# A change to a kernel

A Trainium2 kernel in raw Bass. Each change is traced through the code before it is run; then its result is given, and at the end why.

## The inputs

From the reference program:

~~~python
kernel_name = 'mk_adaln_ffn_d2_seqx_r8_b864f3'
~~~

The reference program's inputs, by name, type and shape:

~~~text
x: float32 [32, 128, 128]
cond_1024: float32 [32, 128]
L0_cond_W_z: float32 [128, 128]
L0_cond_U_z: float32 [128, 128]
L0_cond_C_z: float32 [128, 128]
L0_cond_b_z: float32 [128]
L0_cond_W_r: float32 [128, 128]
L0_cond_U_r: float32 [128, 128]
L0_cond_C_r: float32 [128, 128]
L0_cond_b_r: float32 [128]
L0_cond_W: float32 [128, 128]
L0_cond_U: float32 [128, 128]
L0_cond_C: float32 [128, 128]
L0_cond_b: float32 [128]
L0_ffn_rW: float32 [128, 8]
L0_ffn_rb: float32 [8]
L0_ffn_W1: float32 [8, 128, 512]
L0_ffn_b1: float32 [8, 512]
L0_ffn_W2: float32 [8, 512, 128]
L0_ffn_b2: float32 [8, 128]
L0_ffn_sW1: float32 [2, 128, 512]
L0_ffn_sb1: float32 [2, 512]
L0_ffn_sW2: float32 [2, 512, 128]
L0_ffn_sb2: float32 [2, 128]
L1_cond_Wq1: float32 [128, 128]
L1_cond_bq1: float32 [128]
L1_cond_Wq2: float32 [128, 128]
L1_cond_bq2: float32 [128]
L1_cond_Wk1: float32 [128, 128]
L1_cond_bk1: float32 [128]
L1_cond_Wk2: float32 [128, 128]
L1_cond_bk2: float32 [128]
L1_cond_Wv: float32 [256, 128]
L1_cond_bv: float32 [128]
L1_cond_alpha: float32 []
L1_ffn_wg: float32 [128, 8]
L1_ffn_fc1_w: float32 [8, 512, 128]
L1_ffn_fc1_b: float32 [8, 512]
L1_ffn_fc2_w: float32 [8, 512, 128]
L1_ffn_fc2_b: float32 [8, 128]
L1_ffn_ln_gamma: float32 [128]
L1_ffn_ln_beta: float32 [128]
~~~

## The kernel

This version passes the check below. Parts that the changes do not touch are left out, as marked.

~~~python
from contextlib import ExitStack
import numpy as np
import concourse.bass as bass
from concourse import mybir
F32 = mybir.dt.float32
F32R = mybir.dt.float32r
U32 = mybir.dt.uint32
ALU = mybir.AluOpType
ACT = mybir.ActivationFunctionType
AX = mybir.AxisListType
P = 128
B, T = 32, 128
N = B * T
H = 512
HB = H // P
# ... lines 16 to 19 left out
STEPS = 8
CH = STEPS * B
NCH = N // CH
UNITS = NE0 * HB
CT = CH // P
# ... lines 25 to 46 left out
def unit_at(i, par, s, behind):
    v = s - LAG - behind
    c, cpar, u = (i - 1, 1 - par, v) if v >= 0 else (i - 2, par, v + UNITS)
# ... lines 50 to 69 left out
def build(nc, d, out):
    with ExitStack() as ctx:
        def sb(name, shape, dt=F32):
            return ctx.enter_context(nc.sbuf_tensor(name, shape, dt))
        def sem(name):
            return ctx.enter_context(nc.semaphore(name))
        bank = [ctx.enter_context(nc.psum_tensor(f"bank{i}", [P, 512], F32)) for i in range(8)]
        w_dram = nc.dram_tensor("w_dram", (E, CH), F32, kind="Internal").ap()
# ... lines 78 to 108 left out
        def dispatch(gp, last_slot, g, par, before):
            gp.wait_ge(hs_ready, (g + 1) * 16)
            gp.wait_ge(pos_ready, g + 1)
            gp.tensor_tensor(touched[:, par:par + 1], iota8[:, 0:1], iota8[:, 0:1], ALU.add).then_inc(touch, 1)
            for j in range(GRP):
                if j == GRP // 2 and not (isinstance(g, int) and g == NG - 1):
                    atleast(gp, sent_rows[1 - par], 16 * GRP * TOPK * before)
                    gp.wait_ge(hid_kept, (g + 2) * 16)
                    gp.tensor_tensor(touched[:, 2:3], iota8[:, 0:1], iota8[:, 0:1], ALU.add).then_inc(hs_free, 1)
                for q in range(TOPK):
                    k = j * TOPK + q
                    gp.indirect_dma_start(out=slots, out_offset=bass.IndirectOffsetOnAxis(ap=posi[par][:, k:k + 1], axis=0),
                                          in_=hs[par][:, j * ROWW:(j + 1) * ROWW], in_offset=None,
                                          bounds_check=last_slot, oob_is_err=False).then_inc(sent_rows[par], 16)
        phase_scan(nc, d, locals())
        phase_attention(nc, d, locals())
        phase_experts(nc, d, locals())
        phase_norm(nc, d, locals(), out)
def load_expert_weights(sp, d, raw, wts_in, e):
    q = e % 2
    sp.dma_start(raw[q][:, 0:H].rearrange("p (m n) -> p m n", m=HB), d["L1_ffn_fc1_w"][e].rearrange("(m p) n -> p m n", p=P)).then_inc(wts_in[q], 16)
    sp.dma_start(raw[q][:, H:2 * H].rearrange("p (m n) -> p m n", m=HB), d["L1_ffn_fc2_w"][e].rearrange("(m p) n -> p m n", p=P)).then_inc(wts_in[q], 16)
def mm3(pe, out, a_hi, a_lo, b_hi, b_lo, start, stop):
    pe.matmul(out, a_hi, b_hi, start=start, stop=False, skip_group_check=True)
    pe.matmul(out, a_hi, b_lo, start=False, stop=False, skip_group_check=True)
    return pe.matmul(out, a_lo, b_hi, start=False, stop=stop, skip_group_check=True)
def phase_scan(nc, d, m):
    bank, ident, identr, vecs, vecT = m["bank"], m["ident"], m["identr"], m["vecs"], m["vecT"]
    condT, xT, x1T, wide, w_hi, w_lo, raw = (m[k] for k in ("condT", "xT", "x1T", "wide", "w_hi", "w_lo", "raw"))
    iota8, zt, g_f, g_hi, g_lo, alphaT = (m[k] for k in ("iota8", "zt", "g_f", "g_hi", "g_lo", "alphaT"))
    w_dram, slots, results = m["w_dram"], m["slots"], m["results"]
    alph, s1, a1, e1, a1_pe, a1_dve = (m[k] for k in ("alph", "s1", "a1", "e1", "a1_pe", "a1_dve"))
    wb = wide[:, 0:E * CH]
    BF16 = mybir.dt.bfloat16
    with ExitStack() as ctx:
        def sb(name, shape, dt=F32):
            return ctx.enter_context(nc.sbuf_tensor(name, shape, dt))
        def sem(name):
            return ctx.enter_context(nc.semaphore(name))
        xrows = sb("xrows", [P, CH])
        condr = sb("condr", [B + 3, P])
        bcol = sb("bcol", [P, 3])
        wx = sb("wx", [P, 3 * P])
# ... lines 152 to 161 stand in the diff
        vb_lo = sb("vb_lo", [P, 3 * B], F32R)
        x_hi = sb("x_hi", [P, CH], F32R)
        x_lo = sb("x_lo", [P, CH], F32R)
        h = [sb(f"h{i}", [P, CH]) for i in range(2)]
        h_hi = [sb(f"h_hi{i}", [P, CH], F32R) for i in range(2)]
        h_lo = [sb(f"h_lo{i}", [P, CH], F32R) for i in range(2)]
        tzr = sb("tzr", [P, 2 * B])
        rh = sb("rh", [P, B])
        z = sb("z", [P, B])
        kept = sb("kept", [P, B])
        hh = sb("hh", [P, B])
        zhh = sb("zhh", [P, B])
        acc = sb("acc", [P, CH])
        tmp = [sb(f"tmp{i}", [P, CH]) for i in range(2)]
        sbias = sb("sbias", [P, 1])
        rw = sb("rw", [P, E])
        rbb = sb("rbb", [P, E])
        lg = sb("lg", [P, CT * E])
        mx = sb("mx", [P, CT * 8])
        ix = sb("ix", [P, CT * 8], U32)
        ixf = sb("ixf", [P, CT * 2])
        lgmax = sb("lgmax", [P, 1])
        dlt = sb("dlt", [P, CT])
        th = sb("th", [P, CT])
        p0 = sb("p0", [P, CT])
        p1 = sb("p1", [P, CT])
        oh0 = sb("oh0", [P, CT * E])
        oh1 = sb("oh1", [P, CT * E])
        wt = sb("wt", [P, CT * E])
        wT = sb("wT", [E, CH])
        wq1 = sb("wq1", [P, P])
        wk1 = sb("wk1", [P, P])
        bq1 = sb("bq1", [B, P])
        bk1 = sb("bk1", [B, P])
        q1 = sb("q1", [B, P])
        k1 = sb("k1", [B, P])
        scan_in = sem("scan_in"); small_in = sem("small_in"); x_in = sem("x_in"); w_in = [sem(f"w_in{e}") for e in range(NE0)]
        a1_in = sem("a1_in")
        zeroed = sem("zeroed")
        ident_ready = sem("ident_ready"); setup_pe = sem("setup_pe"); setup_dve = sem("setup_dve")
        vec_pe = sem("vec_pe"); vec_step = sem("vec_step")
# ... lines 203 to 211 stand in the diff
        gate_acc = sem("gate_acc"); gate_step = sem("gate_step"); gate_tanh = sem("gate_tanh"); wT_acc = sem("wT_acc")
        wT_ready = sem("wT_ready"); w_out = sem("w_out"); wb_ready = sem("wb_ready")
        zr_bank, hh_bank = bank[0], bank[1]
        gate_bank = bank[7]
        xt_cols = gate_bank[:, CH:2 * CH]
        x1T_tb = x1T[:].rearrange("p (b t) -> p t b", b=B)
        GSTEPS = 10 + 2 * CT
        def half(a, k):
            return a[:, k * CH:(k + 1) * CH]
        def w1_out(cpar, u):
            return half(bank[2 + (u + cpar) % 3], 0)
        def y_out(cpar, k):
            return half(bank[5 + (cpar + k) % 2], 0)
        LO_POOL, HI_DVE = (1, 3), (0,)
        def gf(u):
            return half(g_f[u % 2], u // 2 % 2)
        def ghi(u):
            return half(g_hi[u % 4], u // 4 % 2)
        def glo(u):
            return half(g_lo[u % 4], u // 4 % 2)
        def on_pool(u):
            return u % 4 in LO_POOL
        def on_dve(u):
            return not on_pool(u)
        def hi_on_dve(u):
            return u % 8 in HI_DVE
        def units_up_to(mine, c, u):
            return sum(map(mine, range(UNITS))) * c + sum(map(mine, range(u + 1)))
        def lo_wait(eng, c, u, back=0):
            mine, done = (on_pool, lo_pool) if on_pool(u) else (on_dve, lo_dve)
            atleast(eng, done, units_up_to(mine, c, u) - sum(map(mine, range(back))))
        def loaded(e):
            if e < 4:
                return wide[:, e * 2 * H:(e + 1) * 2 * H]
            return x1T[:, (e - 4) * 2 * H:(e - 3) * 2 * H] if e < 8 else raw[e - 8][:]
        SPLIT_AT = {1: (0, 0), 2: (0, 1), 4: (2, 0), 5: (2, 1), 7: (4, 0), 8: (4, 1), 10: (6, 0), 11: (6, 1), 14: (8, 0), 15: (8, 1)}
        def w1(part, e, hb):
            return part[:, e * 2 * H + hb * P:e * 2 * H + (hb + 1) * P]
        def w2(part, e, hb):
            return part[:, e * 2 * H + H + hb * P:e * 2 * H + H + (hb + 1) * P]
        with nc.Block() as block:
            @block.sync
            def _(sp):
# ... lines 255 to 282 left out
                def body(i, par, nslots):
# ... lines 284 to 286 left out
                    if nslots == UNITS and within(i - 1, NCH - 1):
# ... lines 288 to 293 left out
                        sp.dma_start(wb, w_dram.rearrange("e n -> (e n)").rearrange("(a n) -> a n", a=1).broadcast_to([P, E * CH])).then_inc(wb_ready, 16)
# ... lines 295 to 311 left out
            def _(gp):
# ... lines 313 to 317 left out
                for e in range(1, NE0, 2):
# ... lines 319 to 322 left out
                    gp.tensor_tensor(w_lo[:, o], loaded(e), w_hi[:, o], ALU.subtract).then_inc(w_lo_pool, 1)
# ... lines 324 to 326 left out
                def body(i, par, nslots):
                    for s in range(nslots):
                        at = unit_at(i, par, s, 1)
                        if at and on_pool(at[2]):
# ... lines 331 to 333 left out
                            gp.tensor_tensor(glo(u), gf(u), ghi(u), ALU.subtract).then_inc(lo_pool, 1)
                        at = unit_at(i, par, s, BEHIND + 2)
# ... lines 336 to 342 left out
            def _(pe):
                def turn_x(n):
                    pe.wait_ge(x_in, 16 * CT * (n + 1))
                    atleast(pe, x_kept, n)
                    atleast(pe, wT_ready, n - 1)
                    for k in range(CT):
                        t = pe.transpose(xt_cols[:, k * P:(k + 1) * P], xrows[:, k * P:(k + 1) * P], ident[:])
                    t.then_inc(xt_acc, 1)
                def prefill(n, q):
                    if q == 0:
                        atleast(pe, x_split, 2 * n + 2)
                    if q < 2:
                        dst = zr_bank[:].rearrange("p (s c) -> p s c", s=STEPS)[:, :, q * B:(q + 1) * B]
                    else:
                        dst = half(hh_bank, 0).rearrange("p (s c) -> p s c", s=STEPS)
                    mm3(pe, dst, wx_hi[:, q * P:(q + 1) * P], wx_lo[:, q * P:(q + 1) * P],
                        x_hi[:].rearrange("p (s b) -> p s b", b=B), x_lo[:].rearrange("p (s b) -> p s b", b=B), q != 1, False)
                    for v in (vb_hi, vb_lo):
                        r = v[:, q * B:(q + 1) * B].unsqueeze(1).broadcast_to([P, STEPS, B])
                        t = pe.matmul(dst, identr[:], r, start=False, stop=False, skip_group_check=True)
                    t.then_inc(prefilled, 1)
                pe.wait_ge(ident_ready, 2)
                turn_x(0)
                pe.wait_ge(scan_in, NSCAN)
                pe.wait_ge(x_split, 2)
                pe.transpose(gate_bank[:, 0:B + 3], condr[:], ident[0:B + 3, 0:B + 3]).then_inc(setup_pe, 1)
                pe.wait_ge(setup_dve, 2)
                for g in range(3):
                    t = pe.matmul(bank[4][:, g * B:(g + 1) * B], cv[:, g * P:(g + 1) * P], condT[:], start=(g == 0), stop=(g == 2), skip_group_check=True)
                t.then_inc(setup_pe, 1)
                pe.wait_ge(setup_dve, SETUP_DVE)
                for q in range(2):
                    prefill(0, q)
                def vectors():
                    pe.wait_ge(small_in, NSMALL)
                    pe.transpose(gate_bank[:, 0:NVEC], vecs[0:NVEC, :], ident[0:NVEC, 0:NVEC]).then_inc(vec_pe, 1)
                def a1_products():
                    pe.wait_ge(a1_in, 80)
                    pe.matmul(bank[5][0:B, 0:P], condT[:], wq1[:], start=True, stop=True, skip_group_check=True)
                    pe.matmul(bank[5][0:B, P:2 * P], condT[:], wk1[:], start=False, stop=True, skip_group_check=True).then_inc(a1_pe, 1)
                def scan_part(i, par, p):
# ... lines 384 to 396 stand in the diff
                def first_layer(c, cpar, u):
                    e, hb = u // HB, u % HB
                    if u == 0:
                        pe.wait_ge(h_split, 2 * (c + 1))
                    if isinstance(c, int) and c == 0 and hb == 0:
                        if e % 2:
                            pe.wait_ge(w_lo_pool, e // 2 + 1)
                        else:
                            pe.wait_ge(w_lo_dve, e + 2)
                    atleast(pe, gelu_done, 2 * (UNITS * c + u - (1 if cpar == 0 and u < 2 else 2)))
                    mm3(pe, w1_out(cpar, u), w1(w_hi, e, hb), w1(w_lo, e, hb), h_hi[cpar][:], h_lo[cpar][:], True, True).then_inc(w1_done, 1)
                def second_layer(c, cpar, u):
                    e, hb = u // HB, u % HB
                    k, first, last = group_of(u)
                    if first:
                        atleast(pe, y_read, NGRP * c + k - 1)
                    lo_wait(pe, c, u)
                    mm3(pe, y_out(cpar, k), w2(w_hi, e, hb), w2(w_lo, e, hb), ghi(u), glo(u), first, last).then_inc(w2_done, 1)
                def gates(c, cpar):
                    pe.wait_ge(h_ready, STEPS * (c + 1) + 1)
                    atleast(pe, wT_ready, c)
                    atleast(pe, x_kept, min(c + 2, NCH) if isinstance(c, int) else c + 2)
                    for k in range(CT):
                        t = pe.matmul(gate_bank[:, k * E:(k + 1) * E], h[cpar][:, k * P:(k + 1) * P], rw[:], start=(k == 0), stop=(k == CT - 1), skip_group_check=True)
                    t.then_inc(gate_acc, 1)
                def body(i, par, nslots):
                    scan, more, ffn = within(i, NCH - 1), within(i, NCH - 2), within(i - 1, NCH - 1)
                    for s in range(nslots):
                        if scan and s in PART_OF_SLOT:
                            scan_part(i, par, PART_OF_SLOT[s])
                        if isinstance(i, int) and i == 0 and s == 5:
                            vectors()
                        if isinstance(i, int) and i == 0 and s == 10:
                            a1_products()
                        if scan and s == 0:
                            prefill(i, 2)
                        if more and s == part_slot(2 * STEPS - 1):
                            for q in range(2):
                                prefill(i + 1, q)
                        at = unit_at(i, par, s, 0)
                        if at:
                            first_layer(*at)
                        at = unit_at(i, par, s, BEHIND)
                        if at:
                            second_layer(*at)
                        if ffn and s == 1:
                            gates(i - 1, 1 - par)
                        if ffn and s == 7:
                            pe.wait_ge(gate_step, GSTEPS * i)
                            for k in range(CT):
                                t = pe.transpose(gate_bank[0:E, k * P:(k + 1) * P], wt[:, k * E:(k + 1) * E], ident[:])
                            t.then_inc(wT_acc, 1)
                        if more and s == 14:
                            turn_x(i + 1)
                bodies(pe, body)
            @block.scalar
            def _(act):
                for dst, src in (
                    (cv[:, 0:P], d["L0_cond_C_z"]), (cv[:, P:2 * P], d["L0_cond_C_r"]), (cv[:, 2 * P:3 * P], d["L0_cond_C"]),
                    (uh[:, 0:P], d["L0_cond_U_z"]), (uh[:, P:2 * P], d["L0_cond_U_r"]), (uh[:, 2 * P:3 * P], d["L0_cond_U"]),
                ):
                    act.dma_start(dst, src).then_inc(scan_in, 16)
                for dst, src in (
                    (vecs[R_BK2:R_BK2 + 1, :], d["L1_cond_bk2"].rearrange("(a p) -> a p", a=1)),
                    (vecs[R_FB1:R_FB1 + 32, :], d["L1_ffn_fc1_b"].rearrange("s (m p) -> (s m) p", p=P)),
                    (vecs[R_FB2:R_FB2 + 8, :], d["L1_ffn_fc2_b"]),
                    (rw[:], d["L0_ffn_rW"]),
                    (rbb[:], d["L0_ffn_rb"].rearrange("(a p) -> a p", a=1).broadcast_to([P, E])),
                ):
                    act.dma_start(dst, src).then_inc(small_in, 16)
                act.wait_ge(ident_ready, 3)
                act.activation(th[:, 0:1], iota8[:, 0:1], ACT.Gelu).then_inc(gate_tanh, 1)
                for dst, src in (
                    (wq1[:], d["L1_cond_Wq1"]), (wk1[:], d["L1_cond_Wk1"]),
                    (bq1[:], d["L1_cond_bq1"].rearrange("(a p) -> a p", a=1).broadcast_to([B, P])),
                    (bk1[:], d["L1_cond_bk1"].rearrange("(a p) -> a p", a=1).broadcast_to([B, P])),
                    (alph[:], d["L1_cond_alpha"].rearrange("(a p) -> a p", a=1).broadcast_to([B, 1])),
                ):
                    act.dma_start(dst, src).then_inc(a1_in, 16)
                def keep_x(n):
                    act.wait_ge(x_split, 2 * n + 2)
                    act.activation(xT[:, bass.ds(n * CH, CH)], xt_cols, ACT.Identity, bias=sbias[:]).then_inc(x_kept, 1)
                def scan_part(i, par, p):
# ... lines 480 to 487 stand in the diff
                def split_weights(p):
                    e, k = SPLIT_AT[p]
                    act.wait_ge(w_in[e], 32)
                    act.activation(w_hi[:, (2 * e + k) * H:(2 * e + k + 1) * H], loaded(e)[:, k * H:(k + 1) * H], ACT.Copy).then_inc(w_hi_act, 1)
                def gelu(c, cpar, u):
                    act.wait_ge(w1_done, UNITS * c + u + 1)
                    lo_wait(act, c, u, 4)
                    atleast(act, w2_done, UNITS * c + u - 7)
                    bias = vecT[:, R_SB1 + u:R_SB1 + u + 1]
                    act.activation(gf(u), w1_out(cpar, u), ACT.Gelu, bias=bias).then_inc(gelu_done, 2 if hi_on_dve(u) else 1)
                    if not hi_on_dve(u):
                        act.activation(ghi(u), w1_out(cpar, u), ACT.Gelu, bias=bias).then_inc(gelu_done, 1)
                def body(i, par, nslots):
                    scan, more, ffn = within(i, NCH - 1), within(i, NCH - 2), within(i - 1, NCH - 1)
                    for s in range(nslots):
                        if scan and s in PART_OF_SLOT:
                            scan_part(i, par, PART_OF_SLOT[s])
                            if isinstance(i, int) and i == 0 and PART_OF_SLOT[s] in SPLIT_AT:
                                split_weights(PART_OF_SLOT[s])
                        if isinstance(i, int) and i == 0 and s == 10:
                            act.wait_ge(vec_step, 3)
                            keep_x(0)
                        at = unit_at(i, par, s, 1)
                        if at:
                            gelu(*at)
                        if ffn and s == 4:
                            act.wait_ge(gate_step, GSTEPS * (i - 1) + 2 + CT)
                            act.activation(th[:], dlt[:], ACT.Tanh, scale=0.5).then_inc(gate_tanh, 1)
                        if more and s == 17:
                            keep_x(i + 1)
                        if ffn and s == 12:
                            act.wait_ge(wT_acc, i)
                            atleast(act, y_read, NGRP * (i - 1))
                            act.activation(wT[:], gate_bank[0:E, 0:CH], ACT.Copy).then_inc(wT_ready, 1)
                bodies(act, body)
            @block.vector
            def _(dve):
                def split_x(n):
                    dve.wait_ge(xt_acc, n + 1)
                    atleast(dve, prefilled, 3 * n)
                    dve.tensor_copy(x_hi[:], xt_cols).then_inc(x_split, 1)
# ... lines 529 to 557 stand in the diff
                    dve.tensor_copy(vecT[:], gate_bank[:, 0:NVEC]).then_inc(vec_step, 1)
                    dve.wait_ge(vec_step, 1)
                    dve.tensor_tensor(sbias[:], vecT[:, R_SB2:R_SB2 + 1], vecT[:, R_SB2 + 1:R_SB2 + 2], ALU.add).then_inc(vec_step, 1)
                    dve.wait_ge(vec_step, 2)
                    dve.tensor_scalar(sbias[:], sbias[:], 0.5, None, ALU.mult).then_inc(vec_step, 1)
                def a1_scores():
                    dve.wait_ge(a1_pe, 1)
                    dve.tensor_tensor(q1[:], bank[5][0:B, 0:P], bq1[:], ALU.add).then_inc(a1_dve, 1)
                    dve.tensor_tensor(k1[:], bank[5][0:B, P:2 * P], bk1[:], ALU.add).then_inc(a1_dve, 1)
                    dve.wait_ge(a1_dve, 2)
                    dve.tensor_tensor_reduce(out=e1[:], in0=q1[:], in1=k1[:], scale=1.0, scalar=0.0, op0=ALU.mult, op1=ALU.add,
                                             accum_out=s1[:, 0:1]).then_inc(a1_dve, 1)
                    dve.wait_ge(a1_dve, 3)
                    dve.tensor_scalar(a1[:], s1[:, 0:1].broadcast_to([B, P]), SCALE, None, ALU.mult).then_inc(a1_dve, 1)
                    dve.wait_ge(a1_dve, 4)
                    dve.tensor_reduce(s1[:, 1:2], a1[:], AX.X, ALU.max, negate=True).then_inc(a1_dve, 1)
                def scan_part(i, par, p):
                    t = p // 2
# ... lines 576 to 583 stand in the diff
                    else:
                        dve.wait_ge(hh_tanh, n)
                        dve.tensor_tensor(zhh[:], z[:], hh[:], ALU.mult).then_inc(zhh_ready, 1)
# ... lines 587 to 601 stand in the diff
                    o = slice((2 * e + k) * H, (2 * e + k + 1) * H)
                    dve.tensor_tensor(w_lo[:, o], loaded(e)[:, k * H:(k + 1) * H], w_hi[:, o], ALU.subtract).then_inc(w_lo_dve, 1)
                def low_part(c, cpar, u):
                    dve.wait_ge(gelu_done, 2 * (UNITS * c + u + 1))
                    atleast(dve, w2_done, UNITS * c + u - 7)
                    if hi_on_dve(u):
                        dve.tensor_copy(ghi(u), gf(u)).then_inc(hi_dve, 1)
                        dve.wait_ge(hi_dve, units_up_to(hi_on_dve, c, u))
                    dve.tensor_tensor(glo(u), gf(u), ghi(u), ALU.subtract).then_inc(lo_dve, 1)
                def combine(c, cpar, k):
                    last = NSH * HB + k * HB
                    dve.wait_ge(w2_done, UNITS * c + last)
                    y = y_out(cpar, k)
                    if k == 0:
                        atleast(dve, x1_ready, c)
                        dve.wait_ge(x_kept, c + 1)
                        dve.scalar_tensor_tensor(out=acc[:], in0=y, scalar=0.5, in1=xT[:, bass.ds(c * CH, CH)], op0=ALU.mult, op1=ALU.add).then_inc(y_read, 1)
                        return
                    if k == 1:
                        dve.wait_ge(wb_ready, 16 * (c + 1))
                    if k == 2:
                        atleast(dve, x1_ready, c)
                    else:
                        atleast(dve, acc_added, (E - 1) * c + max(k - 2, 0))
                    dve.scalar_tensor_tensor(out=tmp[k % 2][:], in0=y, scalar=vecT[:, R_B2 + k - 1:R_B2 + k], in1=wb[:, (k - 1) * CH:k * CH],
                                             op0=ALU.add, op1=ALU.mult).then_inc(y_read, 1)
                    if k == E:
                        dve.wait_ge(y_read, NGRP * (c + 1))
                        dve.wait_ge(acc_added, (E - 1) * (c + 1))
                        dve.tensor_tensor(x1T_tb[:, bass.ds(c * STEPS, STEPS), :], acc[:].rearrange("p (t b) -> p t b", b=B),
                                          tmp[k % 2][:].rearrange("p (t b) -> p t b", b=B), ALU.add).then_inc(x1_ready, 1)
                def v3(a, w):
                    return a[:].rearrange("p (k e) -> p k e", e=w)
                def gate_a(c):
                    n = GSTEPS * c
                    dve.wait_ge(gate_acc, c + 1)
                    dve.tensor_tensor(v3(lg, E), gate_bank[:, 0:CT * E].rearrange("p (k e) -> p k e", e=E),
                                      rbb[:].unsqueeze(1).broadcast_to([P, CT, E]), ALU.add).then_inc(gate_step, 1)
                    dve.wait_ge(gate_step, n + 1)
# ... lines 641 to 644 left out
                    dve.tensor_tensor(dlt[:].unsqueeze(2), v3(mx, 8)[:, :, 0:1], v3(mx, 8)[:, :, 1:2], ALU.subtract).then_inc(gate_step, 1)
# ... lines 646 to 654 left out
                    dve.wait_ge(gate_step, n + 3)
                    io = iota8[:].unsqueeze(1).broadcast_to([P, CT, E])
                    for q, oh in enumerate((oh0, oh1)):
                        dve.tensor_tensor(v3(oh, E), io, v3(ixf, 2)[:, :, q:q + 1].broadcast_to([P, CT, E]), ALU.is_equal).then_inc(gate_step, 1)
                    dve.wait_ge(gate_step, n + 7)
                    for oh, p in ((oh0, p0), (oh1, p1)):
                        dve.tensor_tensor(v3(oh, E), v3(oh, E), p[:].unsqueeze(2).broadcast_to([P, CT, E]), ALU.mult).then_inc(gate_step, 1)
                    dve.wait_ge(gate_step, n + 9)
                    dve.tensor_tensor(wt[:], oh0[:], oh1[:], ALU.add).then_inc(gate_step, 1)
                def split_h(c, cpar):
                    dve.wait_ge(h_ready, STEPS * (c + 1) + 1)
                    dve.tensor_copy(h_hi[cpar][:], h[cpar][:]).then_inc(h_split, 1)
                    dve.wait_ge(h_split, 2 * c + 1)
                    dve.tensor_tensor(h_lo[cpar][:], h[cpar][:], h_hi[cpar][:], ALU.subtract).then_inc(h_split, 1)
                def body(i, par, nslots):
                    scan, more, ffn = within(i, NCH - 1), within(i, NCH - 2), within(i - 1, NCH - 1)
                    for s in range(nslots):
                        if scan and s in PART_OF_SLOT:
                            scan_part(i, par, PART_OF_SLOT[s])
                            if isinstance(i, int) and i == 0 and PART_OF_SLOT[s] in SPLIT_AT:
                                split_weights(PART_OF_SLOT[s])
                        if isinstance(i, int) and i == 0 and s == 5:
                            vectors()
                        if isinstance(i, int) and i == 0 and s == 12:
                            a1_scores()
                        if ffn and s == 0:
                            split_h(i - 1, 1 - par)
                        at = unit_at(i, par, s, 1)
                        if at and not on_pool(at[2]):
                            low_part(*at)
                        if ffn and s == 3:
                            gate_a(i - 1)
                        if ffn and s == 5:
                            gate_b(i - 1)
                        if more and s == 15:
                            split_x(i + 1)
                        at = unit_at(i, par, s, BEHIND + 1)
                        if at and group_of(at[2])[2]:
# ... lines 693 to 699 stand in the diff
    condT, xT, x1T, wide, alphaT, iota8 = (m[k] for k in ("condT", "xT", "x1T", "wide", "alphaT", "iota8"))
    w_hi, w_lo, raw, slots = m["w_hi"], m["w_lo"], m["raw"], m["slots"]
    gates_all, firsts, firsts_u = m["gates_all"], m["firsts"], m["firsts_u"]
    alph, s1, a1, e1, a1_pe, a1_dve, a1_act, wv1, bvc, wg, att_in = (m[k] for k in ("alph", "s1", "a1", "e1", "a1_pe", "a1_dve", "a1_act", "wv1", "bvc", "wg", "att_in"))
    hs, dispatch, hs_ready, hs_free, pos_ready, posi, hid_kept, wts_in = (m[k] for k in ("hs", "dispatch", "hs_ready", "hs_free", "pos_ready", "posi", "hid_kept", "wts_in"))
    x1rows, hid = xT, wide
    hid3 = hid[:].rearrange("p (b c) -> p b c", c=ROWW)
    GT = GRP * P
    TE = TOPK * E
    ME = GRP * TE
    BF16 = mybir.dt.bfloat16
    with ExitStack() as ctx:
        def sb(name, shape, dt=F32):
            return ctx.enter_context(nc.sbuf_tensor(name, shape, dt))
        def sem(name):
            return ctx.enter_context(nc.semaphore(name))
        cvT = sb("cvT", [P, B])
        lowtri = sb("lowtri", [P, P])
        lowtri_b = sb("lowtri_b", [P, P], BF16)
        ones_b = sb("ones_b", [P, P], BF16)
        xg = sb("xg", [P, GT])
        xg_hi = sb("xg_hi", [P, GT], F32R)
        xg_lo = sb("xg_lo", [P, GT], F32R)
        qT = sb("qT", [P, GT])
        kT = sb("kT", [P, GT])
        vT = sb("vT", [P, GT])
        v = [sb(f"v{i}", [P, GT]) for i in range(2)]
        smax = sb("smax", [P, GRP])
        nsmax = sb("nsmax", [P, GRP])
        pr = sb("pr", [P, GT])
        rs = sb("rs", [P, GRP])
        rinv = sb("rinv", [P, GRP])
        am = sb("am", [P, GT])
        amT = sb("amT", [P, GT])
        hg = sb("hg", [P, GT])
        hT = sb("hT", [P, GT])
        lmax = sb("lmax", [P, GRP]); lsh = sb("lsh", [P, GRP * E]); lex = sb("lex", [P, GRP * E])
        lsum = sb("lsum", [P, GRP]); lrec = sb("lrec", [P, GRP]); sc = sb("sc", [P, GRP * E]); first_sc = sb("first_sc", [P, 1])
# ... lines 738 to 776 left out
        with nc.Block() as block:
            @block.sync
            def _(sp):
                sp.dma_start(xg[:], x1T[:, NX * GT:(NX + 1) * GT]).then_inc(x_in, 16)
                def turn(i, par, load):
# ... lines 782 to 791 left out
                    sp.dma_start(hs[1 - par][:], hid[:, bass.ds(b * GRP * ROWW, GRP * ROWW)]).then_inc(hs_ready, 16)
# ... lines 793 to 819 left out
            def _(pe):
# ... lines 821 to 831 left out
                def turn(i, par, project, soften, attend, route):
                    a, b, r = i + 1, i - 1, i - 2
                    if soften:
# ... lines 835 to 837 left out
                        for j in range(GRP):
                            t = pe.matmul(bs[:, jcols(j)], qT[:, jcols(j)], kT[:, jcols(j)], start=(j == 0), stop=True, skip_group_check=True)
                        t.then_inc(s_acc, 1)
                    if route:
                        pe.wait_ge(hidT_ready, r + 1)
                        for j in range(GRP):
                            t = pe.matmul(bm[:, jcols(j, E)], hT[:, jcols(j)], wg[:], start=(j == 0), stop=True, skip_group_check=True)
# ... lines 845 to 867 left out
                    if attend:
                        pe.wait_ge(aT_ready, b + 1)
                        pe.wait_ge(v_ready, b + 1)
                        for j in range(GRP):
                            t = pe.matmul(bh[:, jcols(j)], amT[:, jcols(j)], v[1 - par][:, jcols(j)], start=(j == 0), stop=True, skip_group_check=True)
# ... lines 873 to 884 left out
                    if route:
# ... lines 886 to 889 left out
                        pe.matmul(cum, lowtri_b[:], mask[:], start=True, stop=False, skip_group_check=True)
                        for j in range(GRP - 1):
                            later = cum[:, (j + 1) * TE:ME].rearrange("p (k c) -> p k c", c=TE)
                            pe.matmul(later, ones_b[:], mask[:, jcols(j, TE)].unsqueeze(1).broadcast_to([P, GRP - 1 - j, TE]),
                                      start=False, stop=False, skip_group_check=True)
                        for j in range(GRP):
                            t = pe.matmul(bk[:, ME:ME + TE], ones_b[:], mask[:, jcols(j, TE)], start=False, stop=(j == GRP - 1), skip_group_check=True)
# ... lines 897 to 899 left out
            def _(act):
                act.activation(e1[:], a1[:], ACT.Exp, bias=s1[:, 1:2], accum_out=s1[:, 2:3]).then_inc(a1_act, 1)
                def turn(i, par, project, soften, attend, route):
# ... lines 903 to 910 left out
                    if soften:
                        act.wait_ge(smax_ready, (i + 1) * 2)
                        atleast(act, a_ready, GRP * i)
                        for j in range(GRP):
                            c = slice(j * P, (j + 1) * P)
                            act.activation(pr[:, c], bs[:, c], ACT.Exp, bias=nsmax[:, j:j + 1], scale=SCALE, accum_out=rs[:, j:j + 1]).then_inc(p_ready, 1)
# ... lines 917 to 932 left out
                    if project:
                        act.wait_ge(vt_acc, a + 1)
                        atleast(act, hid_acc, i)
                        act.activation(v[1 - par][:], br[:], ACT.Copy).then_inc(v_ready, 1)
                pipeline(act, turn)
            @block.vector
            def _(dve):
# ... lines 940 to 949 left out
                dve.tensor_tensor(w_lo[:, 0:3 * P], raw[0][:, 0:3 * P], w_hi[:, 0:3 * P], ALU.subtract).then_inc(w_conv, 1)
# ... lines 951 to 962 left out
                def split(g):
# ... lines 964 to 967 left out
                    dve.tensor_tensor(xg_lo[:], x_cols(g), xg_hi[:], ALU.subtract).then_inc(x_ready, 1)
                def turn(i, par, project, soften, attend, route):
# ... lines 970 to 984 left out
                    if route:
# ... lines 986 to 988 left out
                        k = did(dve.tensor_tensor(v3(lsh, E), lg, lmax[:].unsqueeze(2).broadcast_to([P, GRP, E]), ALU.subtract))
# ... lines 990 to 1020 left out
                    if soften:
# ... lines 1022 to 1025 left out
                        for j in range(GRP):
                            js = slice(j * P, (j + 1) * P)
                            dve.tensor_scalar(am[:, js], pr[:, js], rinv[:, j:j + 1], alphaT[:, bass.ds(i * GRP + j, 1)], ALU.mult, ALU.subtract).then_inc(a_ready, 1)
# ... lines 1029 to 1042 left out
                    if route:
# ... lines 1044 to 1051 left out
                        dve.tensor_tensor(posi[par][:], pos[:], over[:], ALU.add).then_inc(pos_ready, 1)
# ... lines 1053 to 1083 left out
def phase_experts(nc, d, m):
    bank, ident, vecT = m["bank"], m["ident"], m["vecT"]
# ... lines 1086 to 1093 left out
    UN = [(s, hb) for s in range(3) for hb in range(HB)]
    NU = len(UN)
    NY = len(NCK)
    with ExitStack() as ctx:
        def sb(name, shape, dt=F32):
            return ctx.enter_context(nc.sbuf_tensor(name, shape, dt))
        def sem(name):
            return ctx.enter_context(nc.semaphore(name))
# ... lines 1102 to 1137 left out
        with nc.Block() as block:
            @block.sync
            def _(sp):
# ... lines 1141 to 1143 left out
                for par in range(2):
                    sp.wait_ge(sent_rows[par], 16 * TOPK * B // 2)
# ... lines 1146 to 1184 left out
            def _(pe):
# ... lines 1186 to 1202 left out
                def first(e, q, u):
                    s, hb = UN[u]
                    c0, w = NCK[s]
                    if hb == 0:
# ... lines 1207 to 1210 left out
                    a = slice(WB[q] + hb * P, WB[q] + (hb + 1) * P)
                    b_ = slice(XB[q] + c0, XB[q] + c0 + w)
                    mm3(pe, hbank[u % 3][:, 0:w], w_hi[:, a], w_lo[:, a], w_hi[:, b_], w_lo[:, b_], True, True).then_inc(h1_done, 1)
                def second_(e, q, u):
                    s, hb = UN[u]
# ... lines 1216 to 1218 left out
                    if hb == 0:
                        atleast(pe, yT_ready, NY * e + s - 1)
                    atleast(pe, lo_done, NU * e + u + 1)
                    a = slice(WB[q] + H + hb * P, WB[q] + H + (hb + 1) * P)
                    mm3(pe, ybank[(q + s) % 2][:, 0:w], w_hi[:, a], w_lo[:, a], g_hi[u % 4][:, 0:w], g_lo[u % 4][:, 0:w], hb == 0, hb == HB - 1).then_inc(y_done, 1)
# ... lines 1224 to 1253 left out
            def _(act):
# ... lines 1255 to 1263 left out
                def turn(e, q, pair, more):
                    for u in range(NU):
                        s, hb = UN[u]
# ... lines 1267 to 1272 left out
                        b_ = b1c[q][:, hb:hb + 1]
# ... lines 1274 to 1285 left out
            def _(dve):
# ... lines 1287 to 1300 left out
                def columns(e, q, k):
# ... lines 1302 to 1307 left out
                    dve.tensor_tensor(w_lo[:, o], xbank[k % 2][:, 0:nt * P], w_hi[:, o], ALU.subtract).then_inc(xe_ready, 1)
                def fc1(e, q):
                    atleast(dve, fc1_ready, 2 * e + 1)
                    dve.tensor_tensor(w_lo[:, WB[q]:WB[q] + H], xbank[1][:], w_hi[:, WB[q]:WB[q] + H], ALU.subtract).then_inc(fc1_ready, 1)
                def fc2(e, q, half):
# ... lines 1313 to 1316 left out
                    dve.tensor_tensor(w_lo[:, WB[q] + H:WB[q] + 2 * H], raw[q][:, H:2 * H], w_hi[:, WB[q] + H:WB[q] + 2 * H], ALU.subtract).then_inc(fc2_ready, 1)
# ... lines 1318 to 1322 left out
                def turn(e, q, pair, more):
                    for u in range(NU):
# ... lines 1325 to 1327 left out
                        dve.tensor_tensor(g_lo[u % 4][:, 0:w], g_f[u % 2][:, 0:w], g_hi[u % 4][:, 0:w], ALU.subtract).then_inc(lo_done, 1)
# ... lines 1329 to 1359 left out
def phase_norm(nc, d, m, out):
# ... lines 1361 to 1363 left out
    with ExitStack() as ctx:
        def sb(name, shape, dt=F32):
            return ctx.enter_context(nc.sbuf_tensor(name, shape, dt))
        def sem(name):
            return ctx.enter_context(nc.semaphore(name))
# ... lines 1369 to 1389 left out
        with nc.Block() as block:
# ... lines 1391 to 1401 left out
            def _(act):
                def weigh(g):
                    act.wait_ge(y_in[g % YB], 32 * (g // YB + 1))
                    for j in range(GRP):
                        k = TOPK * (g * GRP + j)
                        act.activation(yb[0][g % YB][:, cols(j)], yb[0][g % YB][:, cols(j)], ACT.Copy, scale=gates_all[:, k:k + 1]).then_inc(weighted, 1)
# ... lines 1408 to 1411 left out
                def normalize(g):
                    act.wait_ge(shift_step, 2 * (g + 1))
                    atleast(act, scaled, 2 * (g - 1))
                    for j in range(GRP):
                        act.activation(nrm[g % 2][:, cols(j)], res[g % 3][:, cols(j)], ACT.Identity,
                                       bias=shift[g % 2][:, j:j + 1], scale=rstd[g % 2][:, j:j + 1]).then_inc(nrm_ready, 1)
# ... lines 1418 to 1505 left out
~~~

## The check

Each version is built for the chip and then run in the instruction-level simulator with its race detector on. The run must end, and the outputs must be finite and agree with the reference within bounds. A version can fail by a data race, a semaphore race, a deadlock, NaN or inf, wrong values, a read of memory that it has not written, or a refusal by the build. The simulator fills memory that was never written with NaN and refuses most reads of bytes that still belong to an earlier tile.

## Change 1, to the kernel above

~~~diff
--- before.py
+++ after.py
@@ -152,10 +152,6 @@
         wx_hi = sb("wx_hi", [P, 3 * P], F32R)
         wx_lo = sb("wx_lo", [P, 3 * P], F32R)
         uh = sb("uh", [P, 3 * P])
-        ub = [sb(f"ub{i}", [P, 2 * P], BF16) for i in range(3)]
-        urest = sb("urest", [P, 2 * P])
-        hb_ = [sb(f"hb{i}", [P, B], BF16) for i in range(3)]
-        hrest = sb("hrest", [P, B])
         cv = sb("cv", [P, 3 * P])
         vb = sb("vb", [P, 3 * B])
         vb_hi = sb("vb_hi", [P, 3 * B], F32R)
@@ -203,9 +199,9 @@
         w_hi_pool = sem("w_hi_pool"); w_lo_pool = sem("w_lo_pool"); w_hi_act = sem("w_hi_act"); w_lo_dve = sem("w_lo_dve")
         zt_ready = sem("zt_ready");
         xt_acc = sem("xt_acc"); x_kept = sem("x_kept"); x_split = sem("x_split"); prefilled = sem("prefilled")
-        zr_acc = sem("zr_acc"); zr_tanh = sem("zr_tanh"); rh_ready = sem("rh_ready"); z_ready = sem("z_ready")
+        r_acc = sem("r_acc"); r_tanh = sem("r_tanh"); z_acc = sem("z_acc"); z_tanh = sem("z_tanh"); rh_ready = sem("rh_ready"); z_ready = sem("z_ready")
         kept_ready = sem("kept_ready"); hh_acc = sem("hh_acc"); hh_tanh = sem("hh_tanh"); zhh_ready = sem("zhh_ready")
-        h_ready = sem("h_ready"); hparts = sem("hparts"); hrest_ready = sem("hrest_ready")
+        h_ready = sem("h_ready")
         h_split = sem("h_split"); w1_done = sem("w1_done"); gelu_done = sem("gelu_done")
         lo_dve = sem("lo_dve"); hi_dve = sem("hi_dve"); lo_pool = sem("lo_pool")
         w2_done = sem("w2_done"); y_read = sem("y_read"); acc_added = sem("acc_added"); x1_ready = sem("x1_ready")
@@ -384,13 +380,11 @@
                     t = p // 2
                     n = STEPS * i + t + 1
                     zr = zr_bank[:, t * 2 * B:(t + 1) * 2 * B]
+                    hp = h[par][:, (t - 1) * B:t * B] if t else h[1 - par][:, CH - B:CH]
                     if p % 2 == 0:
-                        for k in range(3):
-                            pe.wait_ge(hparts, 3 * n - 2 + k)
-                            for q in (1, 0):
-                                for j in range(3 - k):
-                                    mm = pe.matmul(zr[:, q * B:(q + 1) * B], ub[j][:, q * P:(q + 1) * P], hb_[k][:], start=False, stop=False, skip_group_check=True)
-                        mm.then_inc(zr_acc, 1)
+                        pe.wait_ge(h_ready, n)
+                        pe.matmul(zr[:, B:2 * B], uh[:, P:2 * P], hp, start=False, stop=False, skip_group_check=True).then_inc(r_acc, 1)
+                        pe.matmul(zr[:, 0:B], uh[:, 0:P], hp, start=False, stop=False, skip_group_check=True).then_inc(z_acc, 1)
                     else:
                         pe.wait_ge(rh_ready, n)
                         pe.matmul(hh_bank[:, t * B:(t + 1) * B], uh[:, 2 * P:3 * P], rh[:], start=False, stop=False, skip_group_check=True).then_inc(hh_acc, 1)
@@ -480,8 +474,10 @@
                     t = p // 2
                     n = STEPS * i + t + 1
                     if p % 2 == 0:
-                        act.wait_ge(zr_acc, n)
-                        act.activation(tzr[:], zr_bank[:, t * 2 * B:(t + 1) * 2 * B], ACT.Tanh, scale=0.5).then_inc(zr_tanh, 1)
+                        act.wait_ge(r_acc, n)
+                        act.activation(tzr[:, B:2 * B], zr_bank[:, t * 2 * B + B:(t + 1) * 2 * B], ACT.Tanh, scale=0.5).then_inc(r_tanh, 1)
+                        act.wait_ge(z_acc, n)
+                        act.activation(tzr[:, 0:B], zr_bank[:, t * 2 * B:t * 2 * B + B], ACT.Tanh, scale=0.5).then_inc(z_tanh, 1)
                     else:
                         act.wait_ge(hh_acc, n)
                         act.activation(hh[:], hh_bank[:, t * B:(t + 1) * B], ACT.Tanh).then_inc(hh_tanh, 1)
@@ -529,29 +525,22 @@
                     dve.wait_ge(x_split, 2 * n + 1)
                     dve.tensor_tensor(x_lo[:], xt_cols, x_hi[:], ALU.subtract).then_inc(x_split, 1)
                 dve.memset(h[1][:, CH - B:CH], 0.0).then_inc(h_ready, 1)
-                for k in range(3):
-                    dve.memset(hb_[k][:], 0.0).then_inc(hparts, 1)
                 split_x(0)
                 dve.wait_ge(setup_pe, 1)
                 dve.tensor_copy(condT[:], gate_bank[:, 0:B]).then_inc(setup_dve, 1)
                 dve.tensor_copy(bcol[:], gate_bank[:, B:B + 3]).then_inc(setup_dve, 1)
                 dve.tensor_scalar(uh[:, 2 * P:3 * P], uh[:, 2 * P:3 * P], 0.5, None, ALU.mult).then_inc(setup_dve, 1)
                 dve.tensor_copy(wx_hi[:], wx[:]).then_inc(setup_dve, 1)
-                dve.tensor_copy(ub[0][:], uh[:, 0:2 * P]).then_inc(setup_dve, 1)
                 dve.wait_ge(ident_ready, 3)
                 dve.tensor_copy(identr[:], ident[:]).then_inc(setup_dve, 1)
-                dve.wait_ge(setup_dve, 6)
+                dve.wait_ge(setup_dve, 5)
                 dve.tensor_tensor(wx_lo[:], wx[:], wx_hi[:], ALU.subtract).then_inc(setup_dve, 1)
-                dve.tensor_tensor(urest[:], uh[:, 0:2 * P], ub[0][:], ALU.subtract).then_inc(setup_dve, 1)
-                dve.wait_ge(setup_dve, 8)
-                dve.tensor_copy(ub[1][:], urest[:]).then_inc(setup_dve, 1)
                 dve.wait_ge(setup_pe, 2)
                 for g in range(3):
                     dve.tensor_scalar(vb[:, g * B:(g + 1) * B], bank[4][:, g * B:(g + 1) * B], bcol[:, g:g + 1], None, ALU.add).then_inc(setup_dve, 1)
-                dve.wait_ge(setup_dve, 12)
-                dve.tensor_tensor(ub[2][:], urest[:], ub[1][:], ALU.subtract).then_inc(setup_dve, 1)
+                dve.wait_ge(setup_dve, 9)
                 dve.tensor_copy(vb_hi[:], vb[:]).then_inc(setup_dve, 1)
-                dve.wait_ge(setup_dve, 14)
+                dve.wait_ge(setup_dve, 10)
                 dve.tensor_tensor(vb_lo[:], vb[:], vb_hi[:], ALU.subtract).then_inc(setup_dve, 1)
                 def vectors():
                     dve.wait_ge(vec_pe, 1)
@@ -576,8 +565,9 @@
                     n = STEPS * i + t + 1
                     hp = h[par][:, (t - 1) * B:t * B] if t else h[1 - par][:, CH - B:CH]
                     if p % 2 == 0:
-                        dve.wait_ge(zr_tanh, n)
+                        dve.wait_ge(r_tanh, n)
                         dve.scalar_tensor_tensor(out=rh[:], in0=tzr[:, B:2 * B], scalar=1.0, in1=hp, op0=ALU.add, op1=ALU.mult).then_inc(rh_ready, 1)
+                        dve.wait_ge(z_tanh, n)
                         dve.tensor_scalar(z[:], tzr[:, 0:B], 0.5, 0.5, ALU.mult, ALU.add).then_inc(z_ready, 1)
                         dve.wait_ge(z_ready, n)
                         dve.scalar_tensor_tensor(out=kept[:], in0=z[:], scalar=-1.0, in1=hp, op0=ALU.add, op1=ALU.mult).then_inc(kept_ready, 1)
@@ -587,15 +577,7 @@
                         dve.wait_ge(zhh_ready, n)
                         dve.wait_ge(kept_ready, n)
                         hn = h[par][:, t * B:(t + 1) * B]
-                        dve.tensor_tensor(hb_[0][:], zhh[:], kept[:], ALU.subtract).then_inc(hparts, 1)
                         dve.tensor_tensor(hn, zhh[:], kept[:], ALU.subtract).then_inc(h_ready, 1)
-                        dve.wait_ge(hparts, 3 * n + 1)
-                        dve.wait_ge(h_ready, n + 1)
-                        dve.tensor_tensor(hb_[1][:], hn, hb_[0][:], ALU.subtract).then_inc(hparts, 1)
-                        dve.tensor_tensor(hrest[:], hn, hb_[0][:], ALU.subtract).then_inc(hrest_ready, 1)
-                        dve.wait_ge(hparts, 3 * n + 2)
-                        dve.wait_ge(hrest_ready, n)
-                        dve.tensor_tensor(hb_[2][:], hrest[:], hb_[1][:], ALU.subtract).then_inc(hparts, 1)
                 def split_weights(p):
                     e, k = SPLIT_AT[p]
                     dve.wait_ge(w_hi_act, e + k + 1)
@@ -693,7 +675,7 @@
                             combine(at[0], at[1], group_of(at[2])[0])
                 bodies(dve, body)
 NSCAN, NSMALL = 13 * 16, 10 * 16
-SETUP_DVE = 15
+SETUP_DVE = 11
 A1_DVE = 7
 def phase_attention(nc, d, m):
     bank, ident, identr, vecT = m["bank"], m["ident"], m["identr"], m["vecT"]
~~~

### Trace

1. The diff, hunk by hunk.
 - SBUF buffers `ub`, `urest`, `hb_`, `hrest` go.
 - Semaphores `zr_acc`, `zr_tanh`, `hparts`, `hrest_ready` go; `r_acc`, `r_tanh`, `z_acc`, `z_tanh` come.
 - PE `scan_part`, even p: the 12 bf16 matmuls become two fp32 matmuls into `zr_bank` (bank 0), r columns first, then z columns, each with its own increment.
 - ACT `scan_part`: one Tanh over 2*B columns becomes two over B columns, behind `r_acc` and `z_acc`.
 - DVE setup: the memsets of `hb_` and the making of `ub` go; wait values on `setup_dve` shrink.
 - DVE even p: `rh` waits on `r_tanh`, `z` on `z_tanh`.
 - DVE odd p: the bf16 parts of h go, with their waits on `hparts`, `h_ready` and `hrest_ready`.
 - `SETUP_DVE` goes from 15 to 11.

2. Setup count. Increments of `setup_dve` in order: condT 1, bcol 2, uh 3, wx_hi 4, identr 5; `wait_ge(setup_dve, 5)` covers wx_hi. Then wx_lo 6, three vb 7 to 9; the wait for 9 covers vb. vb_hi 10, a wait for 10, vb_lo 11. PE waits for `SETUP_DVE` = 11 before `prefill(0, q)`. The counts agree exactly.

3. Are the new operands legal and written? `uh[:, P:2 * P]` and `uh[:, 0:P]` are F32, loaded by ACT's DMAs on `scan_in`, and PE waits for `NSCAN`. `hp` is F32, in the same form as `rh[:]` in the hh matmul. For i=0, t=0, `hp` is `h[1][:, CH - B:CH]`, zeroed by the memset that raises `h_ready` to 1; n = 1 and PE waits for 1. For i=0, t=7, n = 8, the eighth increment came from t=6. For i=1, t=0, n = 9, `hp = h[0][:, 224:256]`, written by the ninth. Every read is of written bytes.

4. Does the loss of DVE's `wait_ge(h_ready, n + 1)` expose its own read of `hp` at the next step? The `rh` instruction waits for `r_tanh` n, which follows ACT's wait on `r_acc` n, which follows PE's wait on `h_ready` n. The write of h has completed by then. This chain also puts the reads of `zhh` and `kept` before their next writes. The suspicion closes.

5. Reuse of `tzr`, `rh` and `z`. ACT overwrites r columns of `tzr` at n+1 only after `r_acc` n+1, hence after `h_ready` n+1. That increment follows `zhh` and `kept` of step n, and so `z_ready` n and the reading of z columns. The r columns were read by the instruction that raised `rh_ready` n, which PE's hh matmul waits for on the path to `hh_tanh`. PE's read of `rh` is finished before `hh_acc` n. Those SBUF hazards are ordered.

6. Now bank 0 within one even part. At n = 1, PE waits for `h_ready` 1 and issues the matmul to `zr[:, B:2 * B]`, columns 32 to 63, with `r_acc` to 1. With no wait between, it issues the matmul to `zr[:, 0:B]`, columns 0 to 31, with `z_acc` to 1. ACT does `wait_ge(r_acc, 1)` and reads `zr_bank[:, 32:64]`. What holds that read away from the z matmul's write? `wait_ge(z_acc, n)` stands after the first activation, so it protects only the second. PE has no wait on `r_tanh` before the z matmul.

7. Do disjoint columns save it? `zr_bank` is `bank[0]`, one [P, 512] fp32 tensor: 2 KiB per partition, a single bank, and both accesses span all 128 partitions. The Trainium skill's page on PSUM says that a TensorE write and a ScalarE read on the same bank and quadrant at once raise `PSUM_COLLISION`, disjoint columns included, and that the guard has to be by bank. In-order completion of matmuls on PE puts r before z, which leaves exactly the window between `r_acc` and `z_acc`. Before the change, the single increment sat on the last of the 12 matmuls, so no PE write to the bank was outstanding when ACT read.

8. Is the overlap tied to one trip? At t=3, n = 4, columns are 224 to 255 for r and 192 to 223 for z, still bank 0. At t=7, n = 8, they are 480 to 511 and 448 to 479. The same pair of accesses is unordered at each of the eight steps of every chunk. The other PE work does not intervene: the two matmuls are adjacent on the queue.

9. The chunk end is a second place. With `more`, PE at `part_slot(2 * STEPS - 1)` runs part 15, waiting on `rh_ready` 8 for i=0, then `prefill(1, 0)`, whose first matmul has start true and writes z columns of bank 0. Formerly `rh_ready` n implied `zr_tanh` n, so both halves had been read. Now it implies only `r_tanh` n; ACT's second Tanh, the one raising `z_tanh` to 8, may still be pending. `prefill` also waits for `x_split` 4, from DVE at slot 15; whether that comes after DVE's wait on `z_tanh` 8 depends on slot constants in left-out lines. This one stays possible, not settled.

10. Could a hang or wrong count come first? Each n gives one increment of `r_acc`, `z_acc`, `r_tanh`, `z_tanh`, and the chain PE, ACT, DVE, PE has no cycle. Full fp32 products replace a three-part bf16 sum, so accuracy raises no concern. The removed buffers only free SBUF.

11. Forecast. Setup counts, h ordering and SBUF reuse hold. The certain fault is ACT's r Tanh reading bank 0 while PE's z matmul writes that bank with no ordering between them, from the first scan step on. The chunk-end prefill against the z Tanh is a further possible race of the same class. The version should fail with a data race in the form of a PSUM bank conflict.

Verdict before the run: it fails with a data race (chance of passing: 5 in 100).

### Result

The version failed with a data race.

~~~text
PsumBankConflict: PSUM bank conflict (core 0): Activation READ(bank0) and the earlier PE WRITE(bank0) both use PSUM bank 0, partitions 0-31, and nothing orders them: the earlier instruction is PE instruction #18 and engine Activation is only synchronized with PE instructions through #17.
Prior Instruction I-997 :  PE Matmult out=[dt.float32@bank0_set:[[512, 128], [1, 32]]] in=[dt.float32@h1_set+224:[[256, 128], [1, 32]], dt.float32@uh_set:[[384, 128], [1, 128]]] start_tensor_calc=False stop_tensor_calc=False tile_size=(128, 128) tile_position=(0, 0)  update:S[z_acc]++1
Current Instruction I-3918 : ACT Activation wait:S[r_acc]>=1 out=[dt.float32@tzr_set+32:[[64, 128], [1, 32]]] in=[dt.float32@bank0_set+32:[[512, 128], [1, 32]], 0, 0.5, 0] func=ActivationFunctionType.Tanh  update:S[r_tanh]++1
~~~

## Trying a fix

Step 6 found it: PE instruction #18, the z matmul raising `z_acc`, writes bank 0 while the Tanh behind `r_acc` >= 1 reads it, synchronized only through #17. PE needs `r_tanh` before z, preserving the early r path; step 9's prefill needs `z_tanh` too.

~~~diff
--- before.py
+++ after.py
@@ -348,4 +348,5 @@
                     if q == 0:
                         atleast(pe, x_split, 2 * n + 2)
+                        atleast(pe, z_tanh, STEPS * n)
                     if q < 2:
                         dst = zr_bank[:].rearrange("p (s c) -> p s c", s=STEPS)[:, :, q * B:(q + 1) * B]
@@ -385,4 +386,5 @@
                         pe.wait_ge(h_ready, n)
                         pe.matmul(zr[:, B:2 * B], uh[:, P:2 * P], hp, start=False, stop=False, skip_group_check=True).then_inc(r_acc, 1)
+                        pe.wait_ge(r_tanh, n)
                         pe.matmul(zr[:, 0:B], uh[:, 0:P], hp, start=False, stop=False, skip_group_check=True).then_inc(z_acc, 1)
                     else:
~~~

The z matmul now follows the r Tanh's read, and each next-chunk prefill follows the last z Tanh: `STEPS * n` counts exactly the earlier steps. The r matmul of the next step already follows `z_tanh` through `kept` and `h_ready`. PE now waits on ACT inside a slot; ACT needs only `r_acc` there, so a cycle is unlikely, though left-out slot constants leave some risk. A hidden fault elsewhere is the other risk; passing is likely. Chance of passing: 84 in 100.

The patched version passed the check.

The run confirms that the patched version passes the check; it was not run on a chip. Ordering z behind `r_tanh` cures the fault and gives up the overlap of the z matmul with the r Tanh. That step 9's prefill "needs `z_tanh` too" is a guess at left-out slot constants: the wait may be redundant, and no run tested it alone. The separate fp32 r and z chains stay.

## Why change 1 failed

The rule that decides, from the Trainium skill's page on PSUM, is order per bank and quadrant, whatever the columns.

A run on a chip can go wrong too. That page measured wrong read data as well as the error at disjoint columns. That these two accesses overlap in time on a chip is likely, but no run on a chip shows it.

The trace in hindsight. The forecast was right. Step 6 decided it, and step 7 supplied the bank rule for disjoint columns; the result confirms both. Step 9, the chunk-end `prefill` against the z Tanh, rested on left-out slot constants and was not shown by a run. The patched version excludes it whatever those constants are: `prefill(n, 0)` waits for `z_tanh` to reach `STEPS * n`, and `prefill(n, 1)` follows it on PE.

To carry over. When one increment after several matmuls into a PSUM bank is split so that a reader can start earlier, check whether a later matmul into the same bank and 32-partition quadrant is still unordered with that reader, even at disjoint columns.
